# A change to a kernel

A Trainium2 kernel in raw Bass. Each change is traced through the code before it is run; then its result is given, and at the end why.

## The inputs

The reference program's inputs, by name, type and shape:

~~~text
x: float32 [16, 128, 256]
ctx_2048: float32 [16, 128, 256]
L0_attn_wq: float32 [256, 256]
L0_attn_wk: float32 [256, 256]
L0_attn_wv: float32 [256, 256]
L0_attn_wo: float32 [256, 256]
L0_attn_inv_freq: float32 [8]
L0_xattn_time_decay: float32 [256]
L0_xattn_time_first: float32 [256]
L0_ffn_w1: float32 [704, 256]
L0_ffn_w2: float32 [704, 256]
L0_ffn_w3: float32 [256, 704]
~~~

## The kernel

This version passes the check below. Parts that the changes do not touch are left out, as marked.

~~~python
from contextlib import ExitStack
import concourse.bass as bass
from concourse import mybir
ALU = mybir.AluOpType
ACT = mybir.ActivationFunctionType
AX = mybir.AxisListType
F32 = mybir.dt.float32
BF16 = mybir.dt.bfloat16
P = 128
TILES = 16
C = 256
HALVES = C // P
HEADS = 16
HD = C // HEADS
HH = HD // 2
PAD = 32
QUADS = P // PAD
BT = 4
BLK = BT * HEADS
MASK_ROWS = HD + BT
HIDDEN = 704
FH = HIDDEN // 2
FCH = 6
TP1 = P + 1
EPS = 1e-5
FLOOR = 1e-5
QMAX = 127.0
MAGIC = 12582912.0
NEG_BIG = -1e30
NEG_INIT = -1e38
SCALE = 1.0 / HD ** 0.5
TWO_PI_A = 6.28125
TWO_PI_B = 0.0019350051879882812
TWO_PI_C = 3.019916050561733e-07
INV_TWO_PI = 0.15915494309189535
PI_BELOW = 3.1415925
DEPTH = 4
LOOP_FROM, LOOP_TO = DEPTH + 2, TILES
STEPS = TILES + DEPTH
class Tile:
    def __init__(self, j, c):
        self.t = 2 * j + c
        self.pair = j + c // 2
        self.slot = c % 2
def wait(eng, sem, count):
    if isinstance(count, int) and count <= 0:
        return
    eng.wait_ge(sem, count)
def carry(eng, sem, count):
    eng.wait_ge(sem, count)
def run_steps(eng, step, ahead=0):
    def straight(s):
        step(lambda d: Tile(0, s - d) if 0 <= s - d < TILES else None)
    for s in range(LOOP_FROM):
        straight(s)
    loop_to = LOOP_TO - 2 * ahead
    with eng.Fori(LOOP_FROM // 2, loop_to // 2) as j:
        for u in range(2):
            step(lambda d: Tile(j, u - d))
    for s in range(loop_to, STEPS):
        straight(s)
def on(tile, stage, *which):
    if tile is not None:
        stage(tile, *which)
class Due:
    def __init__(self):
        self.begun = set()
    def __call__(self, what, tile):
        if tile is None or what in self.begun:
            return False
        self.begun.add(what)
        return True
def decoder_layer(nc, x_in, xT_in, ctxT_in, wqkv_in, wo_in, w1_in, w2_in, w3_in,
                  freq_in, decay_in, first_in, ident_in, pads_in, pos_in, out):
    with ExitStack() as ctx:
        def sb(name, shape, dt=F32):
            return ctx.enter_context(nc.sbuf_tensor(name, shape, dt))
        def ps(name, shape):
            return ctx.enter_context(nc.psum_tensor(name, shape, F32))
        def sem(name):
            return ctx.enter_context(nc.semaphore(name))
# ... lines 82 to 102 left out
        cos_t = sb("cos_t", [P, HH])
        sin_half = sb("sin_half", [P, HH])
        decay = sb("decay", [P, HALVES])
        neg_w = sb("neg_w", [P, HALVES])
        u_bias = sb("u_bias", [P, HALVES])
        w_tab = sb("w_tab", [P, HALVES, TP1])
        eps = sb("eps", [P, 1])
        minus_half = sb("minus_half", [P, 1])
        magic = sb("magic", [P, 1])
# ... lines 112 to 114 left out
        ctxT = [sb(f"ctxT{i}", [P, HALVES, P]) for i in range(2)]
# ... lines 116 to 137 left out
        x1 = [sb(f"x1_{i}", [P, C]) for i in range(2)]
        x2 = [sb(f"x2_{i}", [P, C]) for i in range(2)]
        y_out = sb("y_out", [P, C])
        k_t = sb("k_t", [P, HALVES, TP1])
        pp = sb("pp", [P, HALVES, TP1])
        k_wu = sb("k_wu", [P, 2, HALVES, P])
        gap = sb("gap", [P, 2, HALVES, P])
        gap_cut = sb("gap_cut", [P, 2, 2, HALVES, P])
        ex = sb("ex", [P, 2, 2, HALVES, TP1])
        e1b, e2b = (ex[:, i, 0, :, :] for i in range(2))
        e1, e2 = (ex[:, i, 1, :, 1:TP1] for i in range(2))
        e2v = sb("e2v", [P, HALVES, TP1])
        aa = sb("aa", [P, HALVES, TP1])
        bb = sb("bb", [P, HALVES, TP1])
        num1 = sb("num1", [P, HALVES, P])
        num2 = sb("num2", [P, HALVES, P])
        num = sb("num", [P, HALVES, P])
        den1 = sb("den1", [P, HALVES, P])
        den = sb("den", [P, HALVES, P])
        den_rec = sb("den_rec", [P, HALVES, P])
        yT = sb("yT", [P, HALVES, P])
        amax_x = sb("amax_x", [P, 1])
# ... lines 160 to 184 left out
        ps_kT = ps_yT = ps_w[:, 0:C]
# ... lines 186 to 191 left out
        ld_wkv = sem("ld_wkv")
# ... lines 193 to 197 left out
        consts = sem("consts")
# ... lines 199 to 201 left out
        sines = sem("sines")
        rope_ready = sem("rope_ready")
        decay_exp = sem("decay_exp")
        tables = sem("tables")
        w_sums = sem("w_sums")
        w_total = sem("w_total")
        w_scales = sem("w_scales")
# ... lines 209 to 244 left out
        out_ready = sem("out_ready")
        ln_done = [x1_ready, x2_ready, out_ready]
        k_turned = sem("k_turned")
        k_ready = sem("k_ready")
        k_wu_ready = sem("k_wu_ready")
        pp_done = sem("pp_done")
        gap_done = sem("gap_done")
        cut = [sem(f"cut{i}") for i in range(2)]
        wkv_exped = [sem(f"wkv_exped{i}") for i in range(2)]
        e2v_ready = sem("e2v_ready")
        aa_done = sem("aa_done")
        bb_done = sem("bb_done")
        num1_done = sem("num1_done")
        num2_done = sem("num2_done")
        den1_done = sem("den1_done")
        den_done = sem("den_done")
        den_recips = sem("den_recips")
        num_done = sem("num_done")
        y_ready = sem("y_ready")
        y_turned = sem("y_turned")
        amax_x_done = sem("amax_x_done")
# ... lines 266 to 286 left out
        down_done = sem("down_done")
        weight_pairs = [(w12_raw[:, :, 0, :], w12[:, :, 0, :]), (w12_raw[:, :, 1, :], w12[:, :, 1, :]),
                        (w3_raw[:], w3[:])]
        N_CONST = 10
        block = ctx.enter_context(nc.Block())
        @block.sync
        def _(sp):
            def load_xT(k):
                wait(sp, v_projected, k.t - 1)
                sp.dma_start(xT[k.slot][:], xT_in[bass.ds(k.t, 1)].rearrange("o p h n -> (o p) h n")
                             ).then_inc(ld_xT[k.slot], 16)
            def load_ctx(k):
                wait(sp, e2v_ready, k.t - 1)
                wait(sp, num2_done, k.t - 1)
                sp.dma_start(ctxT[k.slot][:], ctxT_in[bass.ds(k.t, 1)].rearrange("o p h n -> (o p) h n")
                             ).then_inc(ld_ctx[k.slot], 16)
            def load_x(k):
                wait(sp, res_done[0], k.t - 1)
                sp.dma_start(x_res[k.slot][:], x_in[bass.ds(k.t, 1)].rearrange("o p c -> (o p) c")
                             ).then_inc(ld_x[k.slot], 16)
            def store(k):
                wait(sp, out_ready, k.t + 1)
                sp.dma_start(out[bass.ds(k.t, 1)].rearrange("o p c -> (o p) c"), y_out[:]
                             ).then_inc(stored, 16)
            load_xT(Tile(0, 0))
            for h in range(HALVES):
                sp.dma_start(wqkv[:, h, :], wqkv_in[h * P:(h + 1) * P, :]).then_inc(ld_wqkv[h], 16)
            sp.dma_start(ident[:], ident_in).then_inc(ld_masks, 16)
            sp.dma_start(wo[:], wo_in.rearrange("(h p) n -> p h n", p=P)).then_inc(ld_wo, 16)
            def load_ffn_weights():
                for i, w in enumerate((w1_in, w2_in)):
                    sp.dma_start(w12_raw[:, :, i, :], w.rearrange("(h p) n -> p h n", p=P)).then_inc(ld_ffn, 16)
                full = HIDDEN // P
                sp.wait_ge(w3_cleared, 1)
                sp.dma_start(w3_raw[:, 0:full, :],
                             w3_in[0:full * P, :].rearrange("(k p) n -> p k n", p=P)).then_inc(ld_ffn, 16)
                sp.dma_start(w3_raw[0:HIDDEN - full * P, full, :], w3_in[full * P:HIDDEN, :]).then_inc(ld_ffn, 16)
            due = Due()
            def step(at):
                if due("FFN weights", at(1)):
                    load_ffn_weights()
                on(at(-1), load_xT)
                on(at(1), load_ctx)
                on(at(1), load_x)
                on(at(4), store)
            run_steps(sp, step, 1)
            sp.wait_ge(stored, 16 * TILES)
# ... lines 334 to 336 left out
            def turn(dst, src, **kw):
                return mm(dst, src, ident[:], start=True, stop=True, is_transpose=True, **kw)
# ... lines 339 to 346 left out
            def project_v(k):
                wait(pe, v_blocks, k.t)
                for h in range(HALVES):
                    last = mm(ps_v, xT[k.slot][:, h, :], wqkv[:, h, 2 * C:3 * C], start=h == 0, stop=h == 1)
                last.then_inc(v_projected, 1)
            def block_v(k):
                wait(pe, v_dmajor, k.t + 1)
                for jj in range(4):
                    last = turn(ps_vt[:, jj * P:(jj + 1) * P], vD[:, jj * P:(jj + 1) * P])
                last.then_inc(v_blocked, 1)
# ... lines 357 to 405 left out
            def turn_attn(k):
                wait(pe, attn_ready, k.t + 1)
                for h in range(HALVES):
                    last = turn(ps_aT[:, h * P:(h + 1) * P], attn[:, h * P:(h + 1) * P])
                last.then_inc(attn_turned, 1)
            def project_out(k):
                wait(pe, attnT_ready, k.t + 1)
                for h in range(HALVES):
                    last = mm(ps_wo, attnT[:, h, :], wo[:, h, :], start=h == 0, stop=h == 1)
                last.then_inc(wo_done, 1)
# ... lines 416 to 421 left out
            def turn_y(k):
                wait(pe, y_ready, k.t + 1)
                for h in range(HALVES):
                    last = turn(ps_yT[:, h * P:(h + 1) * P], yT[:, h, :])
                last.then_inc(y_turned, 1)
# ... lines 427 to 450 left out
            def down(k):
                wait(pe, hqT_ready, k.t + 1)
                for c in range(FCH):
                    last = mm(ps_b[:, 0:C], hqT[:, c, :], w3[:, c, :], start=c == 0, stop=c == FCH - 1)
                last.then_inc(down_done, 1)
            def sum_weights():
                pe.wait_ge(w_sums, 3)
                mm(ps_a[:, 0:3], ones[:], wsum[:], start=True, stop=True).then_inc(w_total, 1)
            due = Due()
            def step(at):
                on(at(0), project_qk)
                if due("constants", at(0)):
                    for ready, count in ((ld_masks, 32), (consts, N_CONST), (dve_consts, 3), (ld_wo, 16)):
                        pe.wait_ge(ready, count)
                on(at(2), turn_k)
                on(at(1), shift)
                on(at(4), turn_hq)
                on(at(0), project_v)
                on(at(4), down)
                on(at(1), weigh_v, 0)
                on(at(3), turn_xq)
                on(at(1), weigh_v, 1)
                if due("ternary weights", at(3)):
                    pe.wait_ge(ffn_ready, 1)
                on(at(3), up, 0)
                on(at(0), score)
                if due("weight sums", at(0)):
                    sum_weights()
                on(at(1), turn_attn)
                on(at(3), up, 1)
                on(at(1), project_out)
                on(at(0), block_v)
                on(at(2), turn_y)
            run_steps(pe, step)
        @block.scalar
        def _(act):
# ... lines 487 to 489 left out
            act.dma_start(pads[:], pads_in).then_inc(ld_masks, 16)
            act.dma_start(decay[:], decay_in).then_inc(ld_wkv, 16)
            act.dma_start(u_bias[:], first_in).then_inc(ld_wkv, 16)
            act.wait_ge(angle, 7)
            fn(sin_t[:], ang[:], ACT.Sin).then_inc(sines, 1)
            fn(sin_half[:], ang[:], ACT.Sin, scale=0.5).then_inc(sines, 1)
            act.wait_ge(ld_wkv, 32)
            fn(neg_w[:], decay[:], ACT.Exp).then_inc(decay_exp, 1)
            def copy_v(k):
                wait(act, v_projected, k.t + 1)
                wait(act, v_dmajor, k.t)
                fn(v_pad[:, :, 0:HD], ps_v.rearrange("p (h d) -> p h d", d=HD), ACT.Copy).then_inc(v_copied, 1)
            def copy_v_blocks(k):
                wait(act, v_blocked, k.t + 1)
                wait(act, heads_out, k.t - 1)
                fn(v_blk[k.slot][:], ps_vt[:].rearrange("p (j g d) -> p j g d", j=4, g=QUADS),
                   ACT.Copy).then_inc(v_blocks, 1)
            def exp_scores(k, bank):
                wait(act, shifted, 2 * k.t + 1 + bank)
                wait(act, heads_out, k.t)
                fn(probs[:, bank, :], ps_s[:, bank, :], ACT.Exp, scale=SCALE).then_inc(exped[bank], 1)
            def copy_attn(k):
                wait(act, attn_turned, k.t + 1)
                wait(act, wo_done, k.t)
                fn(attnT[:], ps_aT.rearrange("p (h n) -> p h n", h=HALVES),
                   ACT.Copy).then_inc(attnT_ready, 1)
            def copy_k(k):
                wait(act, k_turned, k.t + 1)
                wait(act, pp_done, k.t)
                fn(k_t[:, :, 1:TP1], ps_kT.rearrange("p (h n) -> p h n", h=HALVES), ACT.Copy).then_inc(k_ready, 1)
            def copy_k_wu(k):
                wait(act, k_turned, k.t + 1)
                wait(act, gap_done, k.t)
                for kind, tab in enumerate((neg_w, u_bias)):
                    for h in range(HALVES):
                        last = fn(k_wu[:, kind, h, :], ps_kT[:, h * P:(h + 1) * P], ACT.Identity,
                                  bias=tab[:, h:h + 1])
                last.then_inc(k_wu_ready, 1)
            def exp_gaps(k, i):
                wait(act, cut[i], k.t + 1)
                if i == 0:
                    wait(act, bb_done, k.t)
                    wait(act, den1_done, k.t)
                    wait(act, num1_done, k.t)
                else:
                    wait(act, e2v_ready, k.t)
                    wait(act, den_done, k.t)
                    wait(act, num2_done, k.t)
                fn(ex[:, i, :, :, 1:TP1].rearrange("p w h n -> p (w h) n"),
                   gap_cut[:, i].rearrange("p w h n -> p (w h) n"), ACT.Exp, scale=1.0 - 2.0 * i
                   ).then_inc(wkv_exped[i], 1)
            def scale_x(k):
                wait(act, s_x_ready, k.t + 1)
                wait(act, xq_turned, k.t)
                fn(xq32[:], x2[k.slot][:], ACT.Identity, bias=magic[:], scale=s_x[:]).then_inc(x_scaled, 1)
            def copy_xq(k):
                wait(act, xq_turned, k.t + 1)
                wait(act, up_done, 2 * k.t)
                fn(xqT[:], ps_a[:, 0:C].rearrange("p (h n) -> p h n", h=HALVES), ACT.Identity,
                   bias=neg_magic[:]).then_inc(xqT_ready, 1)
# ... lines 550 to 555 left out
            def copy_up(k, half):
                wait(act, up_done, 2 * k.t + 1 + half)
                wait(act, hid_done, 2 * k.t + half - 1)
                fn(up_s[half][:], ps_b[:, 0:FH], ACT.Copy).then_inc(up_copied, 1)
# ... lines 560 to 573 left out
            def round_weights():
                act.wait_ge(w_scales, 2)
                for i, (raw, dst) in enumerate(weight_pairs):
                    fn(raw, raw, ACT.Identity, bias=magic[:], scale=wrec[:, i:i + 1]).then_inc(w_rounded, 1)
            def scale_h(k):
                wait(act, s_h_ready, k.t + 1)
                wait(act, hq_turned, k.t)
                fn(hq32[:, 0:HIDDEN], hid[:], ACT.Identity, bias=magic[:], scale=s_h[:]).then_inc(h_scaled, 1)
            def copy_hq(k):
# ... lines 583 to 585 left out
                fn(hqT[:, 4:6, :], ps_b[:, C:2 * C].rearrange("p (c n) -> p c n", n=P), ACT.Identity,
                   bias=neg_magic[:]).then_inc(hqT_ready, 1)
            act.wait_ge(consts, N_CONST)
            act.wait_ge(decay_exp, 1)
            act.wait_ge(dve_consts, 3)
            due = Due()
            def step(at):
                on(at(2), layernorm, 0)
                on(at(4), scale_h)
                on(at(2), copy_k_wu)
                on(at(2), copy_k)
                on(at(3), layernorm, 1)
                if due("rounding", at(1)):
                    round_weights()
                on(at(1), exp_scores, 0)
                on(at(4), copy_hq)
                on(at(1), exp_scores, 1)
                on(at(0), copy_v)
                on(at(3), scale_x)
                on(at(2), exp_gaps, 0)
                on(at(3), copy_xq)
                on(at(2), exp_gaps, 1)
                on(at(3), tanh_gate, 0)
                on(at(3), copy_up, 0)
                on(at(1), copy_attn)
                on(at(3), tanh_gate, 1)
                on(at(3), copy_up, 1)
                on(at(0), copy_v_blocks)
                on(at(4), layernorm, 2)
            run_steps(act, step)
        @block.gpsimd
        def _(pool):
            g = nc.gpsimd
            g.memset(hq32[:, HIDDEN:FCH * P], MAGIC).then_inc(consts, 1)
            g.memset(k_t[:, :, 0:1], NEG_INIT).then_inc(consts, 1)
            g.memset(ex[:].rearrange("p i w h n -> p (i w h) n")[:, :, 0:1], 0.0).then_inc(consts, 1)
            g.memset(e2v[:, :, 0:1], 0.0).then_inc(consts, 1)
            g.memset(eps[:], EPS).then_inc(consts, 1)
            g.memset(minus_half[:], -0.5).then_inc(consts, 1)
            g.memset(ones[:], 1.0).then_inc(consts, 1)
            pool.wait_ge(ld_masks, 32)
            g.tensor_copy(qk_rot[:, 0:HEADS, HD:PAD], pads[:, 0:1, :].broadcast_to([P, HEADS, HD])).then_inc(consts, 1)
            g.tensor_copy(qk_rot[:, HEADS:, HD:PAD], pads[:, 1:2, :].broadcast_to([P, HEADS, HD])).then_inc(consts, 1)
            g.tensor_copy(v_pad[:, :, HD:PAD], pads[:, 2:3, :].broadcast_to([P, HEADS, HD])).then_inc(consts, 1)
            pool.wait_ge(consts, N_CONST)
            def rotate(k):
                wait(pool, rope_products, k.t + 1)
                wait(pool, qk_dmajor, k.t)
                g.tensor_tensor(qk_rot[:, :, 0:HH], qk_cos[:, :, 0, :], qk_sin[:, :, 1, :], ALU.subtract)
                g.tensor_tensor(qk_rot[:, :, HH:HD], qk_sin[:, :, 0, :], qk_cos[:, :, 1, :],
                                ALU.add).then_inc(rotated, 1)
            def gaps(k):
                wait(pool, pp_done, k.t + 1)
                wait(pool, k_wu_ready, k.t + 1)
                for i in range(2):
                    wait(pool, cut[i], k.t)
                g.tensor_tensor(gap[:], pp[:, :, 0:P].unsqueeze(1).broadcast_to([P, 2, HALVES, P]), k_wu[:],
                                ALU.subtract).then_inc(gap_done, 1)
            def weigh_ctx(k):
                wait(pool, wkv_exped[1], k.t + 1)
                wait(pool, ld_ctx[k.slot], 16 * (k.pair + 1))
                wait(pool, aa_done, k.t)
                g.tensor_tensor(e2v[:, :, 1:TP1], e2b[:, :, 1:TP1], ctxT[k.slot][:],
                                ALU.mult).then_inc(e2v_ready, 1)
            def numerator_ctx(k):
                wait(pool, wkv_exped[1], k.t + 1)
                wait(pool, num_done, k.t)
                wait(pool, ld_ctx[k.slot], 16 * (k.pair + 1))
                g.tensor_tensor(num2[:], e2, ctxT[k.slot][:], ALU.mult).then_inc(num2_done, 1)
            def denominator(k):
                wait(pool, den1_done, k.t + 1)
                wait(pool, den_recips, k.t)
                g.tensor_tensor(den[:], e2, den1[:], ALU.add).then_inc(den_done, 1)
            def add_num(k):
                wait(pool, num1_done, k.t + 1)
                wait(pool, num2_done, k.t + 1)
                wait(pool, y_ready, k.t)
                g.tensor_tensor(num[:], num1[:], num2[:], ALU.add).then_inc(num_done, 1)
            def divide(k):
                wait(pool, num_done, k.t + 1)
                wait(pool, den_recips, k.t + 1)
                wait(pool, y_turned, k.t)
                g.tensor_tensor(yT[:], num[:], den_rec[:], ALU.mult).then_inc(y_ready, 1)
            def inv_std(k, i):
                wait(pool, mv_done[i], k.t + 1)
                g.tensor_tensor(var_eps[i][:], mv[i][:, 1:2], eps[:], ALU.add).then_inc(eps_added[i], 1)
                wait(pool, eps_added[i], k.t + 1)
                wait(pool, ln_done[i], k.t)
                g.tensor_tensor(rstd[i][:], var_eps[i][:], minus_half[:], ALU.pow).then_inc(rstd_done[i], 1)
                carry(pool, consts, N_CONST)
                wait(pool, rstd_done[i], k.t + 1)
                g.tensor_scalar(nmr[i][:], mv[i][:, 0:1], rstd[i][:], -1.0, ALU.mult, ALU.mult
                                ).then_inc(nmr_done[i], 1)
# ... lines 679 to 694 left out
            def ternary_weights():
                for i, (raw, dst) in enumerate(weight_pairs):
                    pool.wait_ge(w_cut, i + 1)
                    last = g.tensor_scalar(dst, raw, -MAGIC, 1.0, ALU.add, ALU.mult)
                last.then_inc(ffn_ready, 1)
            due = Due()
            def step(at):
                on(at(0), rotate)
                on(at(2), gaps)
                if due("weight scales", at(3)):
                    pool.wait_ge(w_scales, 5)
                on(at(3), ffn_scales)
                on(at(2), weigh_ctx)
                on(at(2), numerator_ctx)
                on(at(2), denominator)
                on(at(3), hidden, 0)
                on(at(2), add_num)
                on(at(4), inv_std, 2)
                on(at(2), divide)
                on(at(3), hidden, 1)
                if due("ternary weights", at(1)):
                    ternary_weights()
                on(at(1), inv_std, 0)
                on(at(2), inv_std, 1)
            run_steps(pool, step)
        @block.vector
        def _(dve):
# ... lines 722 to 734 left out
            dve.wait_ge(angle, 6)
            v.tensor_scalar(ang[:], ang[:], PI_BELOW, -PI_BELOW, ALU.min, ALU.max).then_inc(angle, 1)
            dve.wait_ge(sines, 2)
            v.tensor_tensor(cos_t[:], sin_half[:], sin_half[:], ALU.mult).then_inc(rope_ready, 1)
            dve.wait_ge(rope_ready, 1)
            v.tensor_scalar(cos_t[:], cos_t[:], -2.0, 1.0, ALU.mult, ALU.add).then_inc(rope_ready, 1)
            dve.wait_ge(rope_ready, 2)
            dve.wait_ge(ld_masks, 32)
            v.tensor_scalar(neg_eye[:].rearrange("p a b -> p (a b)"), ident[:], -1.0, None,
                            ALU.mult).then_inc(dve_consts, 1)
            groups = 4 * HEADS
            def rope(k):
# ... lines 747 to 753 left out
            def to_dmajor(k):
                wait(dve, rotated, k.t + 1)
                wait(dve, scores, k.t - 1)
                v.transpose(qkD[k.slot][:].rearrange("p q (t h) -> p q h t", h=HEADS),
                            qk_rot[:].rearrange("p (q h) d -> p q h d", q=2)).then_inc(qk_dmajor, 1)
            def v_to_dmajor(k):
                wait(dve, v_copied, k.t + 1)
                wait(dve, v_blocked, k.t)
                v.transpose(vD[:].rearrange("p (t h) -> p h t", h=HEADS), v_pad[:]).then_inc(v_dmajor, 1)
# ... lines 763 to 768 left out
            def max_rows(k):
                wait(dve, quad_maxed, k.t + 1)
                wait(dve, lo_ready, k.t)
                v.tensor_reduce(row_max[:], quad_max[:], AX.X, ALU.max).then_inc(maxed, 1)
            def max_hi_part(k):
                wait(dve, maxed, k.t + 1)
                wait(dve, shifted, 2 * k.t)
                v.tensor_copy(max_hi[:], row_max[:]).then_inc(hi_ready, 1)
            def max_lo_part(k):
                wait(dve, hi_ready, k.t + 1)
                v.tensor_tensor(max_lo[:], row_max[:], max_hi[:], ALU.subtract).then_inc(lo_ready, 1)
            def heads_to_tokens(k):
                wait(dve, heads_out, k.t + 1)
                wait(dve, attn_ready, k.t)
                v.transpose(o_tok[:], ps_o[:].rearrange("p (t h) -> p h t", h=HEADS)
                            ).then_inc(o_tokens, 1)
            def recip_sums(k):
                wait(dve, o_tokens, k.t + 1)
                v.reciprocal(o_rec[:], o_tok[:, :, HD]).then_inc(o_recips, 1)
# ... lines 788 to 806 left out
            def moments(k, i):
                wait(dve, res_done[i], k.t + 1)
                v.bn_stats(stats[i][:], res[i][:]).then_inc(stats_done[i], 1)
# ... lines 810 to 812 left out
                wait(dve, nmr_done[i], k.t)
                v.bn_aggr(mv[i][:], stats[i][:]).then_inc(mv_done[i], 1)
            def flat(t):
                return t[:].rearrange("p h n -> p (h n)")
            def scan_pp(k):
                wait(dve, k_ready, k.t + 1)
                wait(dve, gap_done, k.t)
                v.tensor_tensor_scan(flat(pp), flat(w_tab), flat(k_t), NEG_INIT, ALU.add, ALU.max
                                     ).then_inc(pp_done, 1)
            def cut_gap(k, i):
                wait(dve, gap_done, k.t + 1)
                wait(dve, wkv_exped[i], k.t)
                if i == 0:
                    v.tensor_scalar(gap_cut[:, 0], gap[:], 0.0, NEG_INIT, ALU.min, ALU.max).then_inc(cut[0], 1)
                else:
                    v.tensor_scalar(gap_cut[:, 1], gap[:], 0.0, -NEG_INIT, ALU.max, ALU.min).then_inc(cut[1], 1)
            def scan_bb(k):
                for i in range(2):
                    wait(dve, wkv_exped[i], k.t + 1)
                wait(dve, den1_done, k.t)
                v.tensor_tensor_scan(flat(bb), e1b.rearrange("p h n -> p (h n)"),
                                     e2b.rearrange("p h n -> p (h n)"), 0.0,
                                     ALU.mult, ALU.add).then_inc(bb_done, 1)
            def scan_aa(k):
                wait(dve, e2v_ready, k.t + 1)
                wait(dve, num1_done, k.t)
                v.tensor_tensor_scan(flat(aa), e1b.rearrange("p h n -> p (h n)"), flat(e2v), 0.0,
                                     ALU.mult, ALU.add).then_inc(aa_done, 1)
            def numerator_state(k):
                wait(dve, aa_done, k.t + 1)
                wait(dve, num_done, k.t)
                v.tensor_tensor(num1[:], e1, aa[:, :, 0:P], ALU.mult).then_inc(num1_done, 1)
            def denominator_part(k):
                wait(dve, bb_done, k.t + 1)
                wait(dve, den_done, k.t)
                v.tensor_tensor(den1[:], e1, bb[:, :, 0:P], ALU.mult).then_inc(den1_done, 1)
            def recip_den(k):
                wait(dve, den_done, k.t + 1)
                wait(dve, y_ready, k.t)
                v.reciprocal(den_rec[:], den[:]).then_inc(den_recips, 1)
            def amax_of_x(k):
                wait(dve, x2_ready, k.t + 1)
                wait(dve, c_x_done, k.t)
                v.tensor_reduce(amax_x[:], x2[k.slot][:], AX.X, ALU.max, apply_absolute_value=True
                                ).then_inc(amax_x_done, 1)
# ... lines 858 to 862 left out
            def recip_x(k):
                wait(dve, c_x_done, k.t + 1)
                wait(dve, x_scaled, k.t)
                v.reciprocal(s_x[:], c_x[:]).then_inc(s_x_ready, 1)
# ... lines 867 to 881 left out
            def recip_h(k):
                wait(dve, c_h_done, k.t + 1)
                wait(dve, s_h_ready, k.t)
                v.reciprocal(rec_h[:], c_h[:]).then_inc(rec_h_done, 1)
            def scale_of_h(k):
                wait(dve, rec_h_done, k.t + 1)
                wait(dve, h_scaled, k.t)
                v.tensor_scalar(s_h[:], rec_h[:], s_h0[:], QMAX, ALU.mult, ALU.mult).then_inc(s_h_ready, 1)
            def scale_of_out(k):
                wait(dve, c_h_done, k.t + 1)
                wait(dve, res_done[2], k.t)
                v.tensor_scalar(s_out[:], c_h[:], k_down[:], None, ALU.mult).then_inc(s_out_ready, 1)
            def wkv_tables():
                dve.wait_ge(decay_exp, 1)
                v.memset(w_tab[:, :, 0:1], NEG_INIT).then_inc(tables, 1)
                v.tensor_scalar(w_tab[:, :, 1:TP1], neg_w[:].unsqueeze(2).broadcast_to([P, HALVES, P]), -1.0,
                                None, ALU.mult).then_inc(tables, 1)
                dve.wait_ge(tables, 2)
            def weight_sums():
                dve.wait_ge(ld_ffn, 64)
                dve.wait_ge(consts, N_CONST)
                for i, (raw, dst) in enumerate(weight_pairs):
                    v.tensor_reduce(wsum[:, i:i + 1], raw, AX.XY, ALU.add, apply_absolute_value=True
                                    ).then_inc(w_sums, 1)
            def cut_weights(i):
                raw, dst = weight_pairs[i]
                dve.wait_ge(w_rounded, i + 1)
                v.tensor_scalar(raw, raw, MAGIC + 1.0, MAGIC - 1.0, ALU.min, ALU.max).then_inc(w_cut, 1)
            def weight_scales():
                dve.wait_ge(w_total, 1)
                v.tensor_scalar(wmean[:], ps_a[:, 0:3], 1.0 / (HIDDEN * C), FLOOR, ALU.mult, ALU.max
                                ).then_inc(w_scales, 1)
                dve.wait_ge(w_scales, 1)
                v.reciprocal(wrec[:], wmean[:]).then_inc(w_scales, 1)
                for dst, i, s in ((k_gate, 0, 0.5), (k_up, 1, 1.0), (k_down, 2, 1.0 / QMAX)):
                    v.tensor_scalar(dst[:], wmean[:, i:i + 1], s, None, ALU.mult).then_inc(w_scales, 1)
            due = Due()
            def step(at):
                if due("weight sums", at(1)):
                    weight_sums()
                    wkv_tables()
                on(at(2), normalise)
                on(at(3), numerator_state)
                on(at(3), recip_den)
                if due("weight scales", at(1)):
                    weight_scales()
                if due("last cut", at(2)):
                    cut_weights(2)
                on(at(1), max_quads)
                on(at(4), gate_up, 1)
                on(at(2), residual, 0)
                on(at(2), moments, 0)
                on(at(1), max_rows)
                on(at(2), mean_var, 0)
                on(at(4), amax_of_h)
                on(at(4), floor_h)
                on(at(3), residual, 1)
                on(at(4), recip_h)
                on(at(1), max_hi_part)
                on(at(4), scale_of_h)
                on(at(3), moments, 1)
                on(at(1), max_lo_part)
                on(at(4), scale_of_out)
                on(at(3), mean_var, 1)
                on(at(0), rope)
                on(at(2), scan_pp)
                on(at(3), amax_of_x)
                on(at(3), floor_x)
                on(at(3), recip_x)
                if due("first cuts", at(1)):
                    cut_weights(0)
                    cut_weights(1)
                on(at(0), to_dmajor)
                on(at(2), cut_gap, 0)
                on(at(4), residual, 2)
                on(at(2), cut_gap, 1)
                on(at(0), v_to_dmajor)
                on(at(4), moments, 2)
                on(at(1), heads_to_tokens)
                on(at(2), scan_bb)
                on(at(1), recip_sums)
                on(at(2), denominator_part)
                on(at(4), mean_var, 2)
                on(at(3), gate_up, 0)
                on(at(2), scan_aa)
            run_steps(dve, step)
_OUT = (TILES, P, C)
def kernel(x, ctx_2048, L0_attn_wq, L0_attn_wk, L0_attn_wv, L0_attn_wo, L0_attn_inv_freq,
           L0_xattn_time_decay, L0_xattn_time_first, L0_ffn_w1, L0_ffn_w2, L0_ffn_w3):
    import numpy as np
    import concourse.bacc as bacc
    from concourse.bass_utils import run_bass_kernel_spmd
    x = np.asarray(x)
    def channels_first(a):
        return np.asarray(a).reshape(TILES, P, HALVES, P).transpose(0, 3, 2, 1)
    def evens_first(w):
        return np.asarray(w).reshape(HEADS, HH, 2, C).transpose(0, 2, 1, 3).reshape(C, C)
    def by_half(p):
        return np.asarray(p).reshape(HALVES, P).T
    token = np.arange(P) % BT
    pads = np.zeros((P, 3, HD), np.float32)
    for r in range(BT):
        pads[:, 0, r] = token == r
        pads[:, 1, r] = np.where(token == r, 0.0, NEG_BIG)
    pads[:, 2, 0] = 1.0
    arrays = {
        "x_in": x,
        "xT_in": channels_first(x),
        "ctxT_in": channels_first(ctx_2048),
        "wqkv_in": np.concatenate([evens_first(L0_attn_wq), evens_first(L0_attn_wk),
                                   np.asarray(L0_attn_wv)], axis=0).T,
        "wo_in": np.asarray(L0_attn_wo).T,
        "w1_in": np.asarray(L0_ffn_w1).T,
        "w2_in": np.asarray(L0_ffn_w2).T,
        "w3_in": np.asarray(L0_ffn_w3).T,
        "freq_in": np.broadcast_to(np.asarray(L0_attn_inv_freq), (P, HH)),
        "decay_in": by_half(L0_xattn_time_decay),
        "first_in": by_half(L0_xattn_time_first),
        "ident_in": np.eye(P, dtype=np.float32),
        "pads_in": pads,
        "pos_in": np.arange(P, dtype=np.float32).reshape(P, 1),
    }
    nc = bacc.Bacc("TRN2", target_bir_lowering=False, num_devices=1)
    args = []
    for name in arrays:
        arrays[name] = np.ascontiguousarray(arrays[name])
        args.append(nc.dram_tensor(name, arrays[name].shape, mybir.dt.from_np(arrays[name].dtype),
                                   kind="ExternalInput").ap())
    args.append(nc.dram_tensor("out", _OUT, F32, kind="ExternalOutput").ap())
    decoder_layer(nc, *args)
    r = run_bass_kernel_spmd(nc, [arrays], core_ids=[0])
    return r.results[0]["out"]
~~~

## The check

Each version is built for the chip and then run in the instruction-level simulator with its race detector on. The run must end, and the outputs must be finite and agree with the reference within bounds. A version can fail by a data race, a semaphore race, a deadlock, NaN or inf, wrong values, a read of memory that it has not written, or a refusal by the build. The simulator fills memory that was never written with NaN and refuses most reads of bytes that still belong to an earlier tile. The race detector takes semaphore waits and drains, with what follows from them, as order. Queue order serves between TensorE's matmuls and transposes, except in the row-tile case below; on another engine it does not order a compute instruction's write after an earlier compute instruction's read, whatever the distance. It also counts as data races, when nothing orders them, two engines on one PSUM bank and 32-partition quadrant, reads included; two matmuls from different row tiles of one tiling mode into one bank and quadrant; and two Pool instructions in which different Q7 cores both read or both write the same 16 partitions, the cores being counted from each operand's start partition. A wait on an engine's compute instruction covers its earlier compute instructions. Most reads of SBUF or PSUM bytes last written under another tensor's name are refused, padding included.

## Change 1, to the kernel above

~~~diff
--- before.py
+++ after.py
@@ -27,7 +27,7 @@
 QMAX = 127.0
 MAGIC = 12582912.0
 NEG_BIG = -1e30
-NEG_INIT = -1e38
+U_CUT = 60.0
 SCALE = 1.0 / HD ** 0.5
 TWO_PI_A = 6.28125
 TWO_PI_B = 0.0019350051879882812
@@ -103,9 +103,12 @@
         cos_t = sb("cos_t", [P, HH])
         sin_half = sb("sin_half", [P, HH])
         decay = sb("decay", [P, HALVES])
-        neg_w = sb("neg_w", [P, HALVES])
+        rate = sb("rate", [P, HALVES])
+        w_step = sb("w_step", [P, HALVES])
+        u_past = sb("u_past", [P, HALVES])
+        u_now = sb("u_now", [P, HALVES])
         u_bias = sb("u_bias", [P, HALVES])
-        w_tab = sb("w_tab", [P, HALVES, TP1])
+        w_tab = sb("w_tab", [P, 2, HALVES, TP1])
         eps = sb("eps", [P, 1])
         minus_half = sb("minus_half", [P, 1])
         magic = sb("magic", [P, 1])
@@ -138,22 +141,10 @@
         x1 = [sb(f"x1_{i}", [P, C]) for i in range(2)]
         x2 = [sb(f"x2_{i}", [P, C]) for i in range(2)]
         y_out = sb("y_out", [P, C])
-        k_t = sb("k_t", [P, HALVES, TP1])
-        pp = sb("pp", [P, HALVES, TP1])
-        k_wu = sb("k_wu", [P, 2, HALVES, P])
-        gap = sb("gap", [P, 2, HALVES, P])
-        gap_cut = sb("gap_cut", [P, 2, 2, HALVES, P])
-        ex = sb("ex", [P, 2, 2, HALVES, TP1])
-        e1b, e2b = (ex[:, i, 0, :, :] for i in range(2))
-        e1, e2 = (ex[:, i, 1, :, 1:TP1] for i in range(2))
-        e2v = sb("e2v", [P, HALVES, TP1])
-        aa = sb("aa", [P, HALVES, TP1])
-        bb = sb("bb", [P, HALVES, TP1])
-        num1 = sb("num1", [P, HALVES, P])
-        num2 = sb("num2", [P, HALVES, P])
-        num = sb("num", [P, HALVES, P])
-        den1 = sb("den1", [P, HALVES, P])
-        den = sb("den", [P, HALVES, P])
+        past = sb("past", [P, 2, HALVES, TP1])
+        now = sb("now", [P, 2, HALVES, P])
+        state = sb("state", [P, 2, HALVES, TP1])
+        frac = sb("frac", [P, 2, HALVES, P])
         den_rec = sb("den_rec", [P, HALVES, P])
         yT = sb("yT", [P, HALVES, P])
         amax_x = sb("amax_x", [P, 1])
@@ -202,6 +193,7 @@
         sines = sem("sines")
         rope_ready = sem("rope_ready")
         decay_exp = sem("decay_exp")
+        u_cuts = sem("u_cuts")
         tables = sem("tables")
         w_sums = sem("w_sums")
         w_total = sem("w_total")
@@ -245,21 +237,12 @@
         out_ready = sem("out_ready")
         ln_done = [x1_ready, x2_ready, out_ready]
         k_turned = sem("k_turned")
-        k_ready = sem("k_ready")
-        k_wu_ready = sem("k_wu_ready")
-        pp_done = sem("pp_done")
-        gap_done = sem("gap_done")
-        cut = [sem(f"cut{i}") for i in range(2)]
-        wkv_exped = [sem(f"wkv_exped{i}") for i in range(2)]
-        e2v_ready = sem("e2v_ready")
-        aa_done = sem("aa_done")
-        bb_done = sem("bb_done")
-        num1_done = sem("num1_done")
-        num2_done = sem("num2_done")
-        den1_done = sem("den1_done")
-        den_done = sem("den_done")
+        k_exped = sem("k_exped")
+        ctx_past = sem("ctx_past")
+        ctx_now = sem("ctx_now")
+        scanned = sem("scanned")
+        frac_done = sem("frac_done")
         den_recips = sem("den_recips")
-        num_done = sem("num_done")
         y_ready = sem("y_ready")
         y_turned = sem("y_turned")
         amax_x_done = sem("amax_x_done")
@@ -287,7 +270,7 @@
         down_done = sem("down_done")
         weight_pairs = [(w12_raw[:, :, 0, :], w12[:, :, 0, :]), (w12_raw[:, :, 1, :], w12[:, :, 1, :]),
                         (w3_raw[:], w3[:])]
-        N_CONST = 10
+        N_CONST = 9
         block = ctx.enter_context(nc.Block())
         @block.sync
         def _(sp):
@@ -296,8 +279,8 @@
                 sp.dma_start(xT[k.slot][:], xT_in[bass.ds(k.t, 1)].rearrange("o p h n -> (o p) h n")
                              ).then_inc(ld_xT[k.slot], 16)
             def load_ctx(k):
-                wait(sp, e2v_ready, k.t - 1)
-                wait(sp, num2_done, k.t - 1)
+                wait(sp, ctx_past, k.t - 1)
+                wait(sp, ctx_now, k.t - 1)
                 sp.dma_start(ctxT[k.slot][:], ctxT_in[bass.ds(k.t, 1)].rearrange("o p h n -> (o p) h n")
                              ).then_inc(ld_ctx[k.slot], 16)
             def load_x(k):
@@ -494,7 +477,9 @@
             fn(sin_t[:], ang[:], ACT.Sin).then_inc(sines, 1)
             fn(sin_half[:], ang[:], ACT.Sin, scale=0.5).then_inc(sines, 1)
             act.wait_ge(ld_wkv, 32)
-            fn(neg_w[:], decay[:], ACT.Exp).then_inc(decay_exp, 1)
+            fn(rate[:], decay[:], ACT.Exp).then_inc(decay_exp, 1)
+            act.wait_ge(decay_exp, 1)
+            fn(w_step[:], rate[:], ACT.Exp, scale=-1.0).then_inc(decay_exp, 1)
             def copy_v(k):
                 wait(act, v_projected, k.t + 1)
                 wait(act, v_dmajor, k.t)
@@ -513,31 +498,15 @@
                 wait(act, wo_done, k.t)
                 fn(attnT[:], ps_aT.rearrange("p (h n) -> p h n", h=HALVES),
                    ACT.Copy).then_inc(attnT_ready, 1)
-            def copy_k(k):
+            def exp_k(k):
                 wait(act, k_turned, k.t + 1)
-                wait(act, pp_done, k.t)
-                fn(k_t[:, :, 1:TP1], ps_kT.rearrange("p (h n) -> p h n", h=HALVES), ACT.Copy).then_inc(k_ready, 1)
-            def copy_k_wu(k):
-                wait(act, k_turned, k.t + 1)
-                wait(act, gap_done, k.t)
-                for kind, tab in enumerate((neg_w, u_bias)):
+                wait(act, scanned, k.t)
+                wait(act, frac_done, k.t)
+                wait(act, ctx_now, k.t)
+                for dst, tab in ((past[:, 0, :, 1:TP1], u_past), (now[:, 0], u_now)):
                     for h in range(HALVES):
-                        last = fn(k_wu[:, kind, h, :], ps_kT[:, h * P:(h + 1) * P], ACT.Identity,
-                                  bias=tab[:, h:h + 1])
-                last.then_inc(k_wu_ready, 1)
-            def exp_gaps(k, i):
-                wait(act, cut[i], k.t + 1)
-                if i == 0:
-                    wait(act, bb_done, k.t)
-                    wait(act, den1_done, k.t)
-                    wait(act, num1_done, k.t)
-                else:
-                    wait(act, e2v_ready, k.t)
-                    wait(act, den_done, k.t)
-                    wait(act, num2_done, k.t)
-                fn(ex[:, i, :, :, 1:TP1].rearrange("p w h n -> p (w h) n"),
-                   gap_cut[:, i].rearrange("p w h n -> p (w h) n"), ACT.Exp, scale=1.0 - 2.0 * i
-                   ).then_inc(wkv_exped[i], 1)
+                        last = fn(dst[:, h, :], ps_kT[:, h * P:(h + 1) * P], ACT.Exp, bias=tab[:, h:h + 1])
+                last.then_inc(k_exped, 1)
             def scale_x(k):
                 wait(act, s_x_ready, k.t + 1)
                 wait(act, xq_turned, k.t)
@@ -586,14 +555,13 @@
                 fn(hqT[:, 4:6, :], ps_b[:, C:2 * C].rearrange("p (c n) -> p c n", n=P), ACT.Identity,
                    bias=neg_magic[:]).then_inc(hqT_ready, 1)
             act.wait_ge(consts, N_CONST)
-            act.wait_ge(decay_exp, 1)
+            act.wait_ge(u_cuts, 3)
             act.wait_ge(dve_consts, 3)
             due = Due()
             def step(at):
                 on(at(2), layernorm, 0)
                 on(at(4), scale_h)
-                on(at(2), copy_k_wu)
-                on(at(2), copy_k)
+                on(at(2), exp_k)
                 on(at(3), layernorm, 1)
                 if due("rounding", at(1)):
                     round_weights()
@@ -602,9 +570,7 @@
                 on(at(1), exp_scores, 1)
                 on(at(0), copy_v)
                 on(at(3), scale_x)
-                on(at(2), exp_gaps, 0)
                 on(at(3), copy_xq)
-                on(at(2), exp_gaps, 1)
                 on(at(3), tanh_gate, 0)
                 on(at(3), copy_up, 0)
                 on(at(1), copy_attn)
@@ -617,9 +583,8 @@
         def _(pool):
             g = nc.gpsimd
             g.memset(hq32[:, HIDDEN:FCH * P], MAGIC).then_inc(consts, 1)
-            g.memset(k_t[:, :, 0:1], NEG_INIT).then_inc(consts, 1)
-            g.memset(ex[:].rearrange("p i w h n -> p (i w h) n")[:, :, 0:1], 0.0).then_inc(consts, 1)
-            g.memset(e2v[:, :, 0:1], 0.0).then_inc(consts, 1)
+            g.memset(past[:].rearrange("p i h n -> p (i h) n")[:, :, 0:1], 0.0).then_inc(consts, 1)
+            g.memset(w_tab[:].rearrange("p i h n -> p (i h) n")[:, :, 0:1], 0.0).then_inc(consts, 1)
             g.memset(eps[:], EPS).then_inc(consts, 1)
             g.memset(minus_half[:], -0.5).then_inc(consts, 1)
             g.memset(ones[:], 1.0).then_inc(consts, 1)
@@ -634,38 +599,30 @@
                 g.tensor_tensor(qk_rot[:, :, 0:HH], qk_cos[:, :, 0, :], qk_sin[:, :, 1, :], ALU.subtract)
                 g.tensor_tensor(qk_rot[:, :, HH:HD], qk_sin[:, :, 0, :], qk_cos[:, :, 1, :],
                                 ALU.add).then_inc(rotated, 1)
-            def gaps(k):
-                wait(pool, pp_done, k.t + 1)
-                wait(pool, k_wu_ready, k.t + 1)
-                for i in range(2):
-                    wait(pool, cut[i], k.t)
-                g.tensor_tensor(gap[:], pp[:, :, 0:P].unsqueeze(1).broadcast_to([P, 2, HALVES, P]), k_wu[:],
-                                ALU.subtract).then_inc(gap_done, 1)
-            def weigh_ctx(k):
-                wait(pool, wkv_exped[1], k.t + 1)
+            def weigh_past(k):
+                wait(pool, k_exped, k.t + 1)
                 wait(pool, ld_ctx[k.slot], 16 * (k.pair + 1))
-                wait(pool, aa_done, k.t)
-                g.tensor_tensor(e2v[:, :, 1:TP1], e2b[:, :, 1:TP1], ctxT[k.slot][:],
-                                ALU.mult).then_inc(e2v_ready, 1)
-            def numerator_ctx(k):
-                wait(pool, wkv_exped[1], k.t + 1)
-                wait(pool, num_done, k.t)
+                wait(pool, scanned, k.t)
+                g.tensor_tensor(past[:, 1, :, 1:TP1], past[:, 0, :, 1:TP1], ctxT[k.slot][:],
+                                ALU.mult).then_inc(ctx_past, 1)
+            def weigh_now(k):
+                wait(pool, k_exped, k.t + 1)
                 wait(pool, ld_ctx[k.slot], 16 * (k.pair + 1))
-                g.tensor_tensor(num2[:], e2, ctxT[k.slot][:], ALU.mult).then_inc(num2_done, 1)
-            def denominator(k):
-                wait(pool, den1_done, k.t + 1)
+                wait(pool, frac_done, k.t)
+                g.tensor_tensor(now[:, 1], now[:, 0], ctxT[k.slot][:], ALU.mult).then_inc(ctx_now, 1)
+            def add_now(k):
+                wait(pool, scanned, k.t + 1)
+                wait(pool, ctx_now, k.t + 1)
                 wait(pool, den_recips, k.t)
-                g.tensor_tensor(den[:], e2, den1[:], ALU.add).then_inc(den_done, 1)
-            def add_num(k):
-                wait(pool, num1_done, k.t + 1)
-                wait(pool, num2_done, k.t + 1)
                 wait(pool, y_ready, k.t)
-                g.tensor_tensor(num[:], num1[:], num2[:], ALU.add).then_inc(num_done, 1)
+                g.tensor_tensor(frac[:].rearrange("p i h n -> p (i h) n"),
+                                state[:].rearrange("p i h n -> p (i h) n")[:, :, 0:P],
+                                now[:].rearrange("p i h n -> p (i h) n"), ALU.add).then_inc(frac_done, 1)
             def divide(k):
-                wait(pool, num_done, k.t + 1)
+                wait(pool, frac_done, k.t + 1)
                 wait(pool, den_recips, k.t + 1)
                 wait(pool, y_turned, k.t)
-                g.tensor_tensor(yT[:], num[:], den_rec[:], ALU.mult).then_inc(y_ready, 1)
+                g.tensor_tensor(yT[:], frac[:, 1], den_rec[:], ALU.mult).then_inc(y_ready, 1)
             def inv_std(k, i):
                 wait(pool, mv_done[i], k.t + 1)
                 g.tensor_tensor(var_eps[i][:], mv[i][:, 1:2], eps[:], ALU.add).then_inc(eps_added[i], 1)
@@ -699,23 +656,21 @@
                 last.then_inc(ffn_ready, 1)
             due = Due()
             def step(at):
-                on(at(0), rotate)
-                on(at(2), gaps)
+                on(at(3), add_now)
+                on(at(3), divide)
+                on(at(4), hidden, 1)
+                on(at(2), inv_std, 0)
+                on(at(3), inv_std, 1)
                 if due("weight scales", at(3)):
                     pool.wait_ge(w_scales, 5)
                 on(at(3), ffn_scales)
-                on(at(2), weigh_ctx)
-                on(at(2), numerator_ctx)
-                on(at(2), denominator)
+                on(at(0), rotate)
+                if due("ternary weights", at(2)):
+                    ternary_weights()
+                on(at(4), inv_std, 2)
+                on(at(2), weigh_past)
+                on(at(2), weigh_now)
                 on(at(3), hidden, 0)
-                on(at(2), add_num)
-                on(at(4), inv_std, 2)
-                on(at(2), divide)
-                on(at(3), hidden, 1)
-                if due("ternary weights", at(1)):
-                    ternary_weights()
-                on(at(1), inv_std, 0)
-                on(at(2), inv_std, 1)
             run_steps(pool, step)
         @block.vector
         def _(dve):
@@ -739,6 +694,11 @@
             dve.wait_ge(rope_ready, 1)
             v.tensor_scalar(cos_t[:], cos_t[:], -2.0, 1.0, ALU.mult, ALU.add).then_inc(rope_ready, 1)
             dve.wait_ge(rope_ready, 2)
+            dve.wait_ge(ld_wkv, 32)
+            v.tensor_scalar(u_now[:], u_bias[:], 0.0, -U_CUT, ALU.min, ALU.max).then_inc(u_cuts, 1)
+            v.tensor_scalar(u_past[:], u_bias[:], -1.0, 0.0, ALU.mult, ALU.min).then_inc(u_cuts, 1)
+            dve.wait_ge(u_cuts, 2)
+            v.tensor_scalar(u_past[:], u_past[:], -U_CUT, None, ALU.max).then_inc(u_cuts, 1)
             dve.wait_ge(ld_masks, 32)
             v.tensor_scalar(neg_eye[:].rearrange("p a b -> p (a b)"), ident[:], -1.0, None,
                             ALU.mult).then_inc(dve_consts, 1)
@@ -813,43 +773,16 @@
                 wait(dve, nmr_done[i], k.t)
                 v.bn_aggr(mv[i][:], stats[i][:]).then_inc(mv_done[i], 1)
             def flat(t):
-                return t[:].rearrange("p h n -> p (h n)")
-            def scan_pp(k):
-                wait(dve, k_ready, k.t + 1)
-                wait(dve, gap_done, k.t)
-                v.tensor_tensor_scan(flat(pp), flat(w_tab), flat(k_t), NEG_INIT, ALU.add, ALU.max
-                                     ).then_inc(pp_done, 1)
-            def cut_gap(k, i):
-                wait(dve, gap_done, k.t + 1)
-                wait(dve, wkv_exped[i], k.t)
-                if i == 0:
-                    v.tensor_scalar(gap_cut[:, 0], gap[:], 0.0, NEG_INIT, ALU.min, ALU.max).then_inc(cut[0], 1)
-                else:
-                    v.tensor_scalar(gap_cut[:, 1], gap[:], 0.0, -NEG_INIT, ALU.max, ALU.min).then_inc(cut[1], 1)
-            def scan_bb(k):
-                for i in range(2):
-                    wait(dve, wkv_exped[i], k.t + 1)
-                wait(dve, den1_done, k.t)
-                v.tensor_tensor_scan(flat(bb), e1b.rearrange("p h n -> p (h n)"),
-                                     e2b.rearrange("p h n -> p (h n)"), 0.0,
-                                     ALU.mult, ALU.add).then_inc(bb_done, 1)
-            def scan_aa(k):
-                wait(dve, e2v_ready, k.t + 1)
-                wait(dve, num1_done, k.t)
-                v.tensor_tensor_scan(flat(aa), e1b.rearrange("p h n -> p (h n)"), flat(e2v), 0.0,
-                                     ALU.mult, ALU.add).then_inc(aa_done, 1)
-            def numerator_state(k):
-                wait(dve, aa_done, k.t + 1)
-                wait(dve, num_done, k.t)
-                v.tensor_tensor(num1[:], e1, aa[:, :, 0:P], ALU.mult).then_inc(num1_done, 1)
-            def denominator_part(k):
-                wait(dve, bb_done, k.t + 1)
-                wait(dve, den_done, k.t)
-                v.tensor_tensor(den1[:], e1, bb[:, :, 0:P], ALU.mult).then_inc(den1_done, 1)
+                return t[:].rearrange("p i h n -> p (i h n)")
+            def scan(k):
+                wait(dve, ctx_past, k.t + 1)
+                wait(dve, frac_done, k.t)
+                v.tensor_tensor_scan(flat(state), flat(w_tab), flat(past), 0.0, ALU.mult, ALU.add
+                                     ).then_inc(scanned, 1)
             def recip_den(k):
-                wait(dve, den_done, k.t + 1)
+                wait(dve, frac_done, k.t + 1)
                 wait(dve, y_ready, k.t)
-                v.reciprocal(den_rec[:], den[:]).then_inc(den_recips, 1)
+                v.reciprocal(den_rec[:], frac[:, 0]).then_inc(den_recips, 1)
             def amax_of_x(k):
                 wait(dve, x2_ready, k.t + 1)
                 wait(dve, c_x_done, k.t)
@@ -892,10 +825,10 @@
                 wait(dve, res_done[2], k.t)
                 v.tensor_scalar(s_out[:], c_h[:], k_down[:], None, ALU.mult).then_inc(s_out_ready, 1)
             def wkv_tables():
-                dve.wait_ge(decay_exp, 1)
-                v.memset(w_tab[:, :, 0:1], NEG_INIT).then_inc(tables, 1)
-                v.tensor_scalar(w_tab[:, :, 1:TP1], neg_w[:].unsqueeze(2).broadcast_to([P, HALVES, P]), -1.0,
-                                None, ALU.mult).then_inc(tables, 1)
+                dve.wait_ge(decay_exp, 2)
+                for i in range(2):
+                    v.tensor_scalar(w_tab[:, i, :, 1:TP1], w_step[:].unsqueeze(2).broadcast_to([P, HALVES, P]), 1.0,
+                                    None, ALU.mult).then_inc(tables, 1)
                 dve.wait_ge(tables, 2)
             def weight_sums():
                 dve.wait_ge(ld_ffn, 64)
@@ -921,7 +854,6 @@
                     weight_sums()
                     wkv_tables()
                 on(at(2), normalise)
-                on(at(3), numerator_state)
                 on(at(3), recip_den)
                 if due("weight scales", at(1)):
                     weight_scales()
@@ -944,7 +876,6 @@
                 on(at(4), scale_of_out)
                 on(at(3), mean_var, 1)
                 on(at(0), rope)
-                on(at(2), scan_pp)
                 on(at(3), amax_of_x)
                 on(at(3), floor_x)
                 on(at(3), recip_x)
@@ -952,18 +883,14 @@
                     cut_weights(0)
                     cut_weights(1)
                 on(at(0), to_dmajor)
-                on(at(2), cut_gap, 0)
                 on(at(4), residual, 2)
-                on(at(2), cut_gap, 1)
                 on(at(0), v_to_dmajor)
                 on(at(4), moments, 2)
                 on(at(1), heads_to_tokens)
-                on(at(2), scan_bb)
                 on(at(1), recip_sums)
-                on(at(2), denominator_part)
                 on(at(4), mean_var, 2)
+                on(at(2), scan)
                 on(at(3), gate_up, 0)
-                on(at(2), scan_aa)
             run_steps(dve, step)
 _OUT = (TILES, P, C)
 def kernel(x, ctx_2048, L0_attn_wq, L0_attn_wk, L0_attn_wv, L0_attn_wo, L0_attn_inv_freq,
~~~

### Trace

1. Hunks in order.
 - Constants: `NEG_INIT` goes, `U_CUT = 60.0` comes.
 - Tables: `neg_w` becomes `rate`, `w_step`, `u_past`, `u_now`. `w_tab` grows to [128,2,2,129].
 - Buffers: the `k_t`…`den` set becomes `past`, `now`, `state`, `frac`.
 - Semaphores: `u_cuts`, `k_exped`, `ctx_past`, `ctx_now`, `scanned`, `frac_done` replace `k_ready`, `k_wu_ready`, the pp, gap, cut, `wkv_exped`, e2v, aa, bb and num ones, `den1_done` and `den_done`. `N_CONST = 9`.
 - Sync: `load_ctx` waits on `ctx_past`, `ctx_now`.
 - Scalar: a second `decay_exp` increment; `exp_k` replaces `copy_k`, `copy_k_wu`, `exp_gaps`; the preamble waits on `u_cuts` 3.
 - Pool: two memsets replace three; `weigh_past`, `weigh_now`, `add_now`; `step` reordered, with `divide`, `hidden` 1 and `inv_std` 0/1 each one index later and ternary weights due at `at(2)`.
 - Vector: `u_cuts` preamble, one `scan`, `wkv_tables` rewritten, `recip_den` reads `frac[:, 0]`.

2. Is 9 the right count? The Pool memsets are `hq32`, `past`, `w_tab`, `eps`, `minus_half`, `ones`: six. The three pad copies make nine, so all `consts` waits can be met.

3. Algebra. The old code kept a maximum `pp`, with aa' = e1b·aa + e2b·v, which is the state e^(-w)·S + e^k·v scaled by e^(-pp). It read `aa[:, :, 0:P]` (the state before the token) and added e^(k+u)·v. The new `w_step` is exp(-exp(decay)), the same factor. `state[..., 0:P] + now` again takes the state before the token.
 - The bias split: u_past = max(min(-u,0),-60), u_now = max(min(u,0),-60). For u=2: -2 and 0. For u=-3: 0 and -3. The difference is u in both, and common factors cancel in the quotient.
 - |u| above 60 would lose accuracy, but the decayed comparison would already be dominated by one side.

4. Can the scan leak between rows? `flat` gives 2·2·129 = 516 elements. Column 0 of each of the four rows has `w_tab` 0 and `past` 0, so state there is 0·previous + 0 = 0. The first token gives 0 + now[0], never 0/0. Order: row 0 is the denominator, row 1 the context-weighted one; `divide` uses `frac[:, 1]` and `den_rec` of `frac[:, 0]`. Consistent.

5. Overflow without the maximum? `turn_k` is left out; `k` enters after the first layer norm stage (`x1`). A normalised row of 256 entries is bounded near 16, and both biases are at most 0, so exponentials stay below about 9e6. A sum of 128 is about 1e9. The lower end, exp(-60-16), is about 1e-33, still a normal fp32, and its reciprocal about 1e33 is finite. Numerator times reciprocal is then of the order of the context values. The ordinary range closes this.

6. Preamble order. Vector reads `u_bias` after `dve.wait_ge(ld_wkv, 32)`, the full count of two DMAs of 16; the Trainium skill's DMA page says only the full increment means the data landed. The in-place `u_past` follows `wait_ge(u_cuts, 2)`, and Scalar waits for 3 before `exp_k`. `w_step` reads `rate` after `decay_exp` 1; `wkv_tables` waits for 2.
 - Is there a cycle between Scalar and Vector? Vector needs `sines` 2 and the loads; Scalar issues those before it waits for `u_cuts`. No cycle.

7. First reads of column 0. Pool writes `w_tab[..., 0:1]` and `past[..., 0:1]`; Vector writes `w_tab[..., 1:]` and waits `tables` 2. Does Vector order itself after Pool? `weight_sums` waits `consts` 9 at step 1 and the first `scan` is at step 2. Yes. Columns 1: of `past[0]` come from `exp_k`, of `past[1]` from `weigh_past`. Every byte has a writer under its own name.

8. Data hazards of the chain for tile 7.
 - `exp_k`: waits `scanned` 7 (the readers of `past` for tile 6, and `weigh_past` through `ctx_past`), `frac_done` 7 and `ctx_now` 7 (the two readers of `now[0]`).
 - `weigh_past` waits `k_exped` 8 and `scanned` 7. `weigh_now` waits `frac_done` 7.
 - `scan` waits `ctx_past` 8, which carries `k_exped` 8; it overwrites `state` after `frac_done` 7.
 - `add_now` waits `scanned` 8, `ctx_now` 8, and `den_recips` 7 with `y_ready` 7 for both readers of `frac`.
 - `recip_den` overwrites `den_rec` after `y_ready` 7; `divide` overwrites `yT` after `y_turned` 7.
 - `load_ctx` for tile 7 waits both counts at 6, covering tile 5 in that slot.

 Each write after a read has its own wait.

9. PSUM. `ps_kT` and `ps_yT` are the same columns. Can `turn_y` overwrite what `exp_k` still reads? `y_ready` follows `frac_done`, `scanned`, `ctx_past`, `k_exped`; the increment sits on the last of four ACTIVATEs in a strict FIFO engine. Closed. `turn_k`'s waits are left out and so are `residual`'s; if `turn_k` follows the read of `ps_yT`, the same chain covers `exp_k`. As before, `y_ready` needs `recip_den` in the following Vector step, so `turn_y` has not moved against Vector's work.

10. Slot order, a possible cycle. Take step 10. PE ends step 9 with `turn_y` of tile 7, which needs `divide` of tile 7, now first in Pool's step 10. `add_now(7)` needs `scan(7)` from Vector step 9. `divide(7)` needs `recip_den(7)` at the head of Vector step 10, behind `normalise(8)`. The attention of tile 8 ran in PE step 9 before `turn_y`. So PE is released.
 - Pool continues: `hidden(6,1)` after `gate_up(6,1)`, which precedes `residual(8,0)`; `inv_std(8,0)` after `mean_var(8,0)`; `inv_std(7,1)` after `mean_var(7,1)`; `ffn_scales(7)`; `rotate(10)`, needed by `to_dmajor(10)`; `inv_std(6,2)` after `mean_var(6,2)`; `weigh_past(8)`; then `hidden(7,0)` after `gate_up(7,0)`.
 - Vector's list has the producers in the same order, `scan` after `mean_var` 2 and before `gate_up` 0. `amax_of_h(6)` needs only `hidden(6,1)`, already early in Pool.
 - `exp_k(8)` needs `frac_done` 8, the first Pool item of step 10, and precedes `layernorm(7,1)`, which waits for `inv_std`, independent of `exp_k`.

 No cycle appears in the printed lines. `ffn_scales`, `hidden` and `residual` are left out in part, so their waits are not checked.

11. First and last trips. Step 2: `inv_std(0,0)`, then `ternary_weights` waits `w_cut` 3; cuts 0 and 1 are in Vector step 1, cut 2 in step 2 before `residual`. PE needs `ffn_ready` only in step 3. `weigh_past(0)` waits `scanned` 0, skipped in straight code. At the tail, step 19 runs `at(4)` for tile 15, so `hidden(15,1)` and `inv_std(15,2)` run, and `add_now(15)` runs at step 18.
 - Sync at step s loads ctx for s-1, one step ahead of its Pool use, and waits for the tile two before it.

12. Legality. `add_now` operands are all [128,4,128] SBUF; Pool touches no PSUM. The Q7 cores each keep their own partitions, all operands starting at partition 0. `exp_k` passes per-partition bias columns as before. Scan inputs both start at partition 0. SBUF use shrinks. No printed line still uses a removed name.

13. Weighing. No fault survives. The riskiest new access is `exp_k` overwriting `now[:, 0]` and `past[:, 0]`, closed by its three waits on `scanned`, `frac_done` and `ctx_now`. Residual risk lies in the moved Pool slots against waits in unseen lines, a deadlock first, and in values. The forecast is a pass.

Verdict before the run: it passes the check (chance of passing: 88 in 100).

### Result

The version passed the check.

## Why change 1 passed

A near version deadlocked:

~~~text
DeadlockException: Deadlock detected!
simulate(): machine quiescent with 11 timeline(s) still parked — deadlock:
  Core 0: DVE waits for PL, PL waits for DVE.
  The program has branches, so an instruction said to be still to come may never run.
  Core 0: DVE is stuck at I-3114 (EventSemaphore, just before kernel.py:780): ctx_past (Sem179) is 2 and must be >= 3. PL I-2456 (TensorTensor, kernel.py:606) would add 1, but comes 5 instructions after I-2447, where PL is stuck; 5 more instructions would add to it.
[cut]
~~~

From that version to this one:

~~~diff
--- before.py
+++ after.py
@@ -888,7 +888,7 @@
                 on(at(4), moments, 2)
                 on(at(1), heads_to_tokens)
-                on(at(2), scan)
                 on(at(1), recip_sums)
                 on(at(4), mean_var, 2)
+                on(at(2), scan)
                 on(at(3), gate_up, 0)
             run_steps(dve, step)
~~~

The easiest place to break is the slot order between Vector and Pool inside one step. In Pool's `step`, `on(at(4), inv_std, 2)` stands before `on(at(2), weigh_past)`, and `inv_std` begins with `wait(pool, mv_done[i], k.t + 1)`. Vector alone raises `mv_done[2]`, in `mean_var`. Vector's `scan` begins with `wait(dve, ctx_past, k.t + 1)`, which only `weigh_past` raises. Each queue runs in order, so `mean_var` 2 must precede `scan`; the passing version has `on(at(4), mean_var, 2)` and then `on(at(2), scan)`.

The near version had `scan` ahead of `recip_sums` and `mean_var` 2. At step 4, the first with a tile at `at(4)`, Vector waits for tile 2's context product while Pool waits for tile 0's variance. The message agrees: `ctx_past (Sem179) is 2 and must be >= 3`, and the TensorTensor I-2456 that would add 1 stands behind I-2447, where PL is stuck. The message does not name the semaphore on which PL is stuck; it is likely `mv_done[2]`. The rule comes from the code's two queue orders and the message's wait pair.

The overwrites in `exp_k` are ordered by its waits on `scanned`, `frac_done` and `ctx_now`.

On a chip. No chip run of this version is shown, and a pass in the simulator leaves that open.

The trace in hindsight. The forecast was right. Step 10 decided it: it set Pool's "`inv_std(6,2)` after `mean_var(6,2)`; `weigh_past(8)`" against Vector's "`scan` after `mean_var` 2", which is exactly the order the near version broke. Recounted, the nine `consts` increments, the 516 scan elements and the tile numbers at steps 10 and 19 hold. One slip stands in step 10: it calls `divide` of tile 7 first in Pool's step, where `add_now` stands before it; its conclusion does not depend on that. Step 13 ranked the overwrite in `exp_k` riskiest, though the near run shows the slot order breaking; it did list deadlock first among residual risks. Steps 5 and 9 rest on the left-out `turn_k`, and step 10 in part on `ffn_scales`, `hidden`, `residual` and `normalise`. The pass settles those waits and the value range for the check's inputs; the inputs are not printed, so nothing here shows that |u| above 60 was run.

To carry over. When a change moves stages among in-order engine queues that wait on each other, list for each wait what stands ahead of its producer on the other queue, and check that none of it needs a later item of the waiting queue. Do this at the first step in which every stage has a tile, and again at a later one, where `wait` no longer skips any count as 0 or less.
